# A change to a kernel

A Trainium2 kernel in raw Bass. Each change is traced through the code before it is run; then its result is given, and at the end why.

## The inputs

From the reference program:

~~~python
kernel_name = 'mk_early_fusion_d2_tok_img768_r4_c6d47e'
~~~

The reference program's inputs, by name, type and shape:

~~~text
x: float32 [32, 3, 96, 96]
txt: float32 [32, 32, 192]
L0_tok_ln_gamma: float32 [3840]
L0_tok_ln_beta: float32 [3840]
L0_tok_w: float32 [3840, 192]
L0_tok_b: float32 [192]
L0_attn_sp_w: float32 [16, 192]
L0_attn_sp_b: float32 [16]
L0_attn_in_w: float32 [576, 192]
L0_attn_in_b: float32 [576]
L0_attn_out_w: float32 [192, 192]
L0_attn_out_b: float32 [192]
L0_attn_qw: float32 []
L0_ffn_gate_weight: float32 [16, 192]
L0_ffn_Wg: float32 [16, 768, 192]
L0_ffn_Wu: float32 [16, 768, 192]
L0_ffn_Wd: float32 [16, 192, 768]
L0_ffn_Ws_g: float32 [384, 192]
L0_ffn_Ws_u: float32 [384, 192]
L0_ffn_Ws_d: float32 [192, 384]
L1_attn_W: float32 [4, 192, 192]
L1_attn_b: float32 [4, 192]
L1_attn_bn_gamma: float32 [4, 192]
L1_attn_bn_beta: float32 [4, 192]
L1_attn_bn_mean: float32 [4, 192]
L1_attn_bn_var: float32 [4, 192]
L1_ffn_P: float32 [8, 192, 16]
L1_ffn_C: float32 [8, 64, 16]
L1_ffn_W1: float32 [8, 64, 16, 32]
L1_ffn_b1: float32 [8, 64, 32]
L1_ffn_W2: float32 [8, 64, 32, 16]
L1_ffn_b2: float32 [8, 64, 16]
L1_ffn_G1: float32 [128, 64]
L1_ffn_g1b: float32 [64]
L1_ffn_G2: float32 [64, 192]
L1_ffn_g2b: float32 [192]
~~~

## The kernel

This version passes the check below. Parts that the changes do not touch are left out, as marked.

~~~python
from contextlib import ExitStack
import numpy as np
import concourse.bass as bass
from concourse import mybir
F32 = mybir.dt.float32
BF16 = mybir.dt.bfloat16
I32 = mybir.dt.int32
ALU = mybir.AluOpType
ACT = mybir.ActivationFunctionType
AX = mybir.AxisListType.X
ds = bass.ds
B, NI, NT, D = 32, 36, 32, 192
S = NI + NT
T = B * S
KD, DK = 2, 96
SL, NSL = 272, T // 272
BPS = SL // S
H, DH = 12, 16
HC = 3
# ... lines 20 to 22 left out
E, CAP, F, FS = 16, 272, 768, 384
SW = 91
ST = [SW, SW, CAP - 2 * SW]
FC, FSC = F // 128, FS // 128
SS, R, M, HH, G = 8, 16, 64, 32, 64
# ... lines 28 to 30 left out
BIG = 3.0e38
LN_EPS = 1e-5
def batches(ap):
    return ap.rearrange("p (b s) -> p b s", s=S)
def tokens_stage(nc, sb, ps, sem, dram, hT):
    with ExitStack() as st:
# ... lines 37 to 54 left out
        s_small, s_w, s_x, s_h = sem("t_small"), sem("t_w"), sem("t_x"), sem("t_h")
# ... lines 56 to 60 left out
        def _(sp):
# ... lines 62 to 67 left out
            sp.dma_start(hT[:], dram["h0"]).then_inc(s_h, 16)
# ... lines 69 to 72 left out
        def _(act):
# ... lines 74 to 77 left out
            act.wait_ge(s_h, 16)
            act.sem_inc(s_sq, 1)
            act.sem_inc(s_done, 1)
            with act.Fori(0, NPSL) as i:
                act.wait_ge(s_xc, i + 1)
                act.activation(xsq[:], xc[:], ACT.Square).then_inc(s_sq, 1)
# ... lines 84 to 86 left out
                for k in range(KD):
                    act.activation(
                        batches(hT[:, k, :])[:, ds(i * 8, 8), 0:NI],
                        tmp[:, k, :].rearrange("p (b s) -> p b s", s=NI),
                        ACT.Identity, bias=bias[:, k:k + 1]).then_inc(s_done, 1)
        @block.vector
        def _(dve):
            dve.wait_ge(s_small, 65)
            dve.wait_ge(s_w, 32)
            for k in range(5):
                if k:
                    dve.wait_ge(s_gw, NPC * k)
                for c in range(NPC):
# ... lines 100 to 102 left out
                    else:
                        dve.scalar_tensor_tensor(gw[:, c, :], w[:, c, k, :], gam[:, c, k:k + 1],
                                                 gw[:, c, :], ALU.mult, ALU.add).then_inc(s_gw, 1)
            dve.wait_ge(s_biasp, 1)
            dve.tensor_tensor(bias[:], p_bias[:], tb[:], ALU.add).then_inc(s_bias, 1)
# ... lines 108 to 124 left out
        def _(pe):
# ... lines 126 to 134 left out
            pe.sem_inc(s_out, 1)
# ... lines 136 to 153 left out
def layernorm_stage(nc, sb, ps, sem, dram, hT, xn, name, spent=None):
    with ExitStack() as st:
# ... lines 156 to 165 left out
        s_c, s_mean, s_cen, s_sq, s_var = (sem(name + x) for x in ("c", "mean", "cen", "sq", "var"))
        s_sd, s_rstd, s_spr, s_xn = (sem(name + x) for x in ("sd", "rstd", "spr", "xn"))
        block = st.enter_context(nc.Block())
        cols = [slice(j * SL, (j + 1) * SL) for j in range(NSL)]
# ... lines 170 to 182 left out
        def _(act):
            for j in range(NSL):
# ... lines 185 to 187 left out
                act.activation(sq[:, j % 2], xn[:, :, cols[j]], ACT.Square).then_inc(s_sq, 1)
# ... lines 189 to 192 left out
        def _(dve):
            for j in range(NSL):
                dve.wait_ge(s_mean, j + 1)
                dve.tensor_tensor(xn[:, :, cols[j]], hT[:, :, cols[j]],
# ... lines 197 to 200 left out
            for j in range(NSL):
                dve.wait_ge(s_spr, j + 1)
                dve.tensor_tensor(xn[:, :, cols[j]], xn[:, :, cols[j]],
# ... lines 204 to 206 left out
        def _(pe):
# ... lines 208 to 214 left out
            for j in range(NSL):
                if j >= 2:
                    pe.wait_ge(s_cen, j - 1)
                for k in range(KD):
                    mm = pe.matmul(p_mean[j % 2][:], mean_w[:], hT[:, k, cols[j]],
# ... lines 220 to 224 left out
            pe.wait_ge(s_rstd, 1)
            for j in range(NSL):
                if j >= 2:
# ... lines 228 to 234 stand in the diff
        bs = sb(st, "qs_b", [N, 3])
        row_w = sb(st, "qs_row_w", [N, 2 * NSL - 1])
        spread = sb(st, "qs_spread", [NSL, NSL, DK])
# ... lines 238 to 240 left out
        p_a = [ps(st, f"qs_p_a{j}", [N, SL]) for j in range(2)]
        p_b = [ps(st, f"qs_p_b{j}", [N, SL]) for j in range(2)]
        p_n = ps(st, "qs_p_n", [NSL, SL])
        p_s = [ps(st, f"qs_p_s{j}", [N, SL]) for j in range(2)]
        s_c, s_p, s_re, s_im, s_sq = (sem("qs_" + x) for x in ("c", "p", "re", "im", "sq"))
# ... lines 246 to 251 stand in the diff
            sp.dma_start(w[:], dram["sp_w"]).then_inc(s_c, 16)
            sp.dma_start(bs[:], dram["sp_b"]).then_inc(s_c, 16)
        @block.gpsimd
# ... lines 255 to 257 left out
            pool.memset(row_w[:, NSL - 1:NSL], 1.0).then_inc(s_c, 1)
        @block.scalar
        def _(act):
# ... lines 261 to 267 stand in the diff
                act.activation(sq[:, j % 2], p_a[j % 2][:], ACT.Square,
                               bias=bs[:, 0:1]).then_inc(s_sq, 1)
            act.wait_ge(s_n, NSL)
            act.activation(nrm[:], p_n[:], ACT.Sqrt).then_inc(s_nrm, 1)
        @block.vector
        def _(dve):
# ... lines 274 to 280 stand in the diff
            dve.wait_ge(s_inv, 1)
            dve.reciprocal(inv[:], inv[:]).then_inc(s_inv, 1)
            dve.wait_ge(s_re, NSL)
# ... lines 284 to 291 stand in the diff
            def squared_norm(j):
                pe.wait_ge(s_sq, j + 1)
                pe.matmul(p_n[:], row_w[:, NSL - 1 - j:2 * NSL - 1 - j], sq[:, j % 2],
                          start=(j == 0), stop=(j == NSL - 1)).then_inc(s_n, 1)
            pe.wait_ge(s_c, 50)
            for j in range(NSL):
# ... lines 298 to 300 left out
                for p, v in ((p_a, 0), (p_b, 1)):
                    for k in range(KD):
                        mm = pe.matmul(p[j % 2][:], w[:, k, v, :], xn[:, k, cols[j]],
# ... lines 304 to 308 left out
            pe.wait_ge(s_inv, 2)
            for j in range(NSL):
                if j >= 2:
# ... lines 312 to 318 stand in the diff
        w_qk = sb(st, "at_w_qk", [DK, KD, 2, HC, 128])
        b_qk = sb(st, "at_b_qk", [128, 2, HC])
        w_v = sb(st, "at_w_v", [DK, KD, D])
        b_v = sb(st, "at_b_v", [S, D])
        w_o = sb(st, "at_w_o", [DK, KD, D])
        b_o = sb(st, "at_b_o", [DK, KD])
        qw = sb(st, "at_qw", [128, 1])
        gate = sb(st, "at_gate", [128, 2])
# ... lines 327 to 356 stand in the diff
        p_out = p_b[0:DK, 0:KD * S].rearrange("p (k s) -> p k s", k=KD)
# ... lines 358 to 363 stand in the diff
        s_s1, s_max, s_mt, s_qm, s_s2, s_prob = n("s1"), n("max"), n("mt"), n("qm"), n("s2"), n("prob")
        s_pv, s_rden, s_ctx, s_q, s_rq, s_qout = n("pv"), n("rden"), n("ctx"), n("q"), n("rq"), n("qout")
        s_ct, s_ctxT, s_f, s_h = n("ct"), n("ctxT"), n("f"), n("h")
        block = st.enter_context(nc.Block())
        @block.sync
        def _(sp):
            for t, name in ((w_qk, "w_qk"), (b_qk, "b_qk"), (w_v, "w_v"), (b_v, "b_v"), (w_o, "w_o"),
                            (b_o, "b_o"), (qw, "qw"), (ident, "ident")):
                sp.dma_start(t[:], dram[name]).then_inc(s_c, 16)
        @block.gpsimd
        def _(pool):
            for j in range(2):
# ... lines 376 to 387 stand in the diff
                g, v, c = m // 6, m // HC % 2, m % HC
                act.wait_ge(s_proj, 12 * i + m + 1)
                act.activation(qk[g][v][:, c, :], p_proj[m % 2], ACT.Identity, bias=b_qk[:, v, c:c + 1],
                               scale=0.25 if v == 0 else 1.0).then_inc(s_qk, 1)
            def step(b, i):
                at, j = GB * i + b + 1, b % 2
                act.wait_ge(s_xt, at)
# ... lines 395 to 419 stand in the diff
            act.mul(w_o[:], w_o[:], gate[0:DK, 1:2]).then_inc(s_gate, 1)
            act.mul(b_o[:], b_o[:], gate[0:DK, 1:2]).then_inc(s_gate, 1)
            act.mul(b_qk[:, 0], b_qk[:, 0], 0.25).then_inc(s_gate, 1)
            act.wait_ge(s_gate, 7)
            with act.Fori(0, NB) as i:
                act.wait_ge(s_h, GB * i + 1)
                for m in range(12):
                    project(m, i)
                for b in range(GB):
                    step(b, i)
# ... lines 430 to 454 stand in the diff
                dve.reciprocal(rden[:], p_ctx[:, :, DH]).then_inc(s_rden, 1)
                dve.reciprocal(rq[:], p_q[:, D:D + 1]).then_inc(s_rq, 1)
                dve.wait_ge(s_rden, at)
                if b >= 2:
                    dve.wait_ge(s_ct, at - 2)
                dve.tensor_tensor(ctx[j][:].rearrange("p (h d) -> p h d", h=H), p_ctx[:, :, 0:DH],
                                  rden[:].unsqueeze(2).broadcast_to([S, H, DH]),
# ... lines 462 to 466 left out
            def add(b, i):
                at = GB * i + b + 1
                dve.wait_ge(s_f, at)
                for k in range(KD):
                    hb = hT[:, k, ds(i * GB * S + b * S, S)]
# ... lines 472 to 478 stand in the diff
            dve.sem_inc(s_gate, 1)
            dve.wait_ge(s_gate, 7)
            dve.sem_inc(s_h, 1)
# ... lines 482 to 489 stand in the diff
                normalise(GB - 1, i)
                add(GB - 1, i)
        @block.tensor
        def _(pe):
            def project(m, i):
                g, v, c = m // 6, m // HC % 2, m % HC
                if m >= 2:
                    pe.wait_ge(s_qk, 12 * i + m - 1)
                for k in range(KD):
# ... lines 499 to 516 stand in the diff
                if b >= 1:
                    pe.wait_ge(s_vaug, at - 1)
                for k in range(KD):
                    mm = pe.matmul(p_vx[:, 0, :], xg[:, g, k, mine], w_v[:, k, :], start=(k == 0),
                                   stop=(k == KD - 1))
# ... lines 522 to 533 stand in the diff
                pe.wait_ge(s_max, at)
                if b >= 2:
                    pe.wait_ge(s_h, at - 1)
                for c in range(HC):
                    mm = pe.transpose(maxT[:, c, :], nmax[j][:, c].rearrange("p g e -> p (g e)"),
                                      ident[0:S, 0:S])
                mm.then_inc(s_mt, 1)
            def shifted_scores(b, i):
# ... lines 542 to 548 stand in the diff
                pe.wait_ge(s_vaug, at)
# ... lines 550 to 556 stand in the diff
                pe.wait_ge(s_xtok, at)
                pe.matmul(p_q, fexp[j][:], xtok[j][:], start=True, stop=True).then_inc(s_q, 1)
# ... lines 559 to 567 stand in the diff
                pe.wait_ge(s_qout, at)
                pe.wait_ge(s_ctxT, at)
                for k in range(KD):
                    pe.matmul(p_out[:, k, :], qout[j][:, k * DK:(k + 1) * DK], ident_w[:],
                              start=True, stop=False)
                    for kk in range(KD):
# ... lines 574 to 581 stand in the diff
                for m in range(12):
                    project(m, i)
                pe.wait_ge(s_qk, 12 * i + 12)
                for b in range(GB):
# ... lines 586 to 593 stand in the diff
                    if b >= 1:
                        finish(b - 1, i)
                weigh(GB - 1, i)
                turn(GB - 1, i)
                pe.wait_ge(s_h, GB * (i + 1))
                finish(GB - 1, i)
def route_stage(nc, sb, ps, sem, dram, xn, score, thr):
    with ExitStack() as st:
# ... lines 602 to 608 left out
        ident = sb(st, "rt_ident", [128, 128])
# ... lines 610 to 614 left out
        sg = sb(st, "rt_sg", [128, FSC, SL])
        hid = sb(st, "rt_hid", [128, FSC, SL])
        yx = sb(st, "rt_yx", [S, 2, BPS, D])
# ... lines 618 to 623 left out
        s_c, s_logit, s_score = n("const"), n("logit"), n("score")
        s_cand, s_cnt, s_tot, s_keep, s_thr = n("cand"), n("cnt"), n("tot"), n("keep"), n("thr")
        s_xs, s_gu, s_sg, s_hid, s_yxp, s_yx, s_st = (n("xs"), n("gu"), n("sg"), n("hid"), n("yxp"),
                                                      n("yx"), n("stored"))
        rows = dram["rows"].rearrange("(i q p) d -> p i q d", p=S, q=BPS)
        y = dram["y"].rearrange("(i q p) d -> p i q d", p=S, q=BPS)
        block = st.enter_context(nc.Block())
        @block.sync
        def _(sp):
            for t, name in ((w_r, "w_r"), (same, "same"), (bit_i, "bit_i"), (bit_f, "bit_f"),
                            (w_g, "ws_g"), (w_u, "ws_u"), (w_d, "ws_d"), (ident, "ident")):
                sp.dma_start(t[:], dram[name]).then_inc(s_c, 16)
            sp.sem_inc(s_st, 16)
            with sp.Fori(0, NSL) as i:
                sp.wait_ge(s_yx, BPS * (i + 1))
                sp.dma_start(y[:, ds(i, 1)].squeeze(1), yx[:, 0]).then_inc(s_st, 16)
                sp.dma_start(rows[:, ds(i, 1)].squeeze(1), yx[:, 1]).then_inc(s_st, 16)
            sp.wait_ge(s_st, 16 + 32 * NSL)
        @block.gpsimd
        def _(pool):
            pool.memset(thr[:], 0).then_inc(s_thr, 1)
            pool.sem_inc(s_yxp, BPS)
            with pool.Fori(0, NSL) as i:
                pool.wait_ge(s_yxp, BPS * (i + 1))
                pool.tensor_copy(xs[:], xn[:, :, ds(i * SL, SL)]).then_inc(s_xs, 1)
        @block.scalar
        def _(act):
            act.wait_ge(s_logit, 1)
            act.activation(score[:], p_r[:], ACT.Sigmoid).then_inc(s_score, 1)
            with act.Fori(0, NSL) as i:
                for c in range(FSC):
                    act.wait_ge(s_gu, FSC * i + c + 1)
                    act.wait_ge(s_hid, FSC * i + 1)
                    act.activation(sg[:, c, :], p_g[c % 2][:], ACT.Silu).then_inc(s_sg, 1)
                act.wait_ge(s_st, 32 * i + 16)
                for q in range(BPS):
                    act.wait_ge(s_yxp, BPS * (i + 1) + q + 1)
                    act.copy(yx[:, :, q, :], p_yx[q % 2][:]).then_inc(s_yx, 1)
        @block.vector
        def _(dve):
            dve.sem_inc(s_hid, 1)
            dve.wait_ge(s_c, 8 * 16)
            dve.wait_ge(s_score, 1)
            with dve.Fori(0, NSL) as i:
                for b in range(4):
                    at = 4 * i + b + 1
                    dve.wait_ge(s_thr, at)
                    dve.tensor_tensor(cand[:], thr[:], bit_i[:, ds(4 * i + b, 1)],
# ... lines 672 to 675 left out
                    if b < FSC:
                        dve.wait_ge(s_sg, FSC * i + b + 1)
# ... lines 678 to 685 left out
        def _(pe):
# ... lines 687 to 696 left out
            with pe.Fori(0, NSL) as i:
# ... lines 698 to 707 left out
                for q in range(BPS):
                    mine = slice(q * S, (q + 1) * S)
                    if q >= 2:
                        pe.wait_ge(s_yx, BPS * i + q - 1)
# ... lines 712 to 719 left out
def compact_stage(nc, sb, ps, sem, dram, score, thr, index, weight):
    NBT = T // S
    V = 5
    with ExitStack() as st:
        ident = sb(st, "cp_ident", [128, 128])
# ... lines 725 to 755 left out
        s_c, s_d, s_cnt, s_p1, s_sel, s_p2, s_slot, s_pT = (n("const"), n("dve"), n("cnt"), n("p1"), n("sel"),
                                                            n("p2"), n("slot"), n("pT"))
# ... lines 758 to 769 left out
        def _(dve):
            done = [0]
            def step(ins):
                done[0] += 1
                ins.then_inc(s_d, 1)
# ... lines 775 to 787 left out
            dve.tensor_tensor(sel[:], above[:], equal[:], ALU.add).then_inc(s_sel, 1)
            dve.wait_ge(s_sel, 1)
            dve.tensor_tensor_scan(run[:], ones[:], sel[:], 0.0, ALU.mult, ALU.add).then_inc(s_sel, 1)
# ... lines 791 to 794 left out
            dve.tensor_scalar(sel[:], run[:], -1.0, None, ALU.add).then_inc(s_slot, 1)
# ... lines 796 to 818 left out
            dve.sem_inc(s_use, 1)
# ... lines 820 to 860 left out
def experts_stage(nc, sb, ps, sem, dram, index, weight):
    with ExitStack() as st:
        ident = sb(st, "ex_ident", [128, 128])
        rows = sb(st, "ex_rows", [SW, E, 3, D])
        w_gu = [sb(st, f"ex_w_gu{u}", [DK, KD, 2, F]) for u in range(2)]
        w_d = [sb(st, f"ex_w_d{u}", [128, FC, D]) for u in range(2)]
        mine = [sb(st, f"ex_mine{u}", [SW, 3, D]) for u in range(2)]
        wts = [sb(st, f"ex_wts{u}", [SW, 3]) for u in range(2)]
        xT = [sb(st, f"ex_xT{u}", [DK, KD, CAP]) for u in range(2)]
        sg = sb(st, "ex_sg", [128, 2, CAP])
# ... lines 871 to 877 left out
        s_c, s_got, s_w, s_mine = n("const"), [n("got0"), n("got1")], [n("w0"), n("w1")], n("mine")
        s_xp, s_x, s_gu, s_sg, s_hid = n("xp"), n("x"), n("gu"), n("sg"), n("hid")
# ... lines 880 to 882 left out
        def _(sp):
            sp.dma_start(ident[:], dram["ident"]).then_inc(s_c, 16)
            sp.sem_inc(s_yp, 6)
            with sp.Fori(0, E // 2) as i:
                for u in range(2):
                    sp.wait_ge(s_yp, 6 * i + 3 * (u + 1))
                    sp.dma_start(w_gu[u][:], dram["we_gu"][ds(2 * i + u, 1)].squeeze(0)).then_inc(s_w[u], 16)
                    sp.dma_start(w_d[u][:], dram["we_d"][ds(2 * i + u, 1)].squeeze(0)).then_inc(s_w[u], 16)
        @block.gpsimd
        def _(pool):
            pool.wait_ge(s_blank, 1)
            for e in range(E):
                if e >= 2:
                    pool.wait_ge(s_got[e % 2], 48 * (e // 2))
                for r in range(3):
                    pool.indirect_dma_start(
                        out=rows[0:ST[r], e, r, :], out_offset=None, in_=dram["rows"],
                        in_offset=bass.IndirectOffsetOnAxis(ap=index[0:ST[r], e, r:r + 1], axis=0),
                        bounds_check=T - 1).then_inc(s_got[e % 2], 16)
            pool.sem_inc(s_yo, 2)
            for e in range(E):
                pool.wait_ge(s_y, e + 1)
                if e >= 1:
                    pool.wait_ge(s_add, 48 * e)
                    pool.sem_inc(s_yo, 1)
                for r in range(3):
                    pool.indirect_dma_start(
                        out=dram["y"], in_=yo[e % 2][0:ST[r], r, :], in_offset=None,
                        out_offset=bass.IndirectOffsetOnAxis(ap=index[0:ST[r], e, r:r + 1], axis=0),
                        bounds_check=T - 1, compute_op=ALU.add).then_inc(s_add, 16)
            pool.wait_ge(s_add, 48 * E)
        @block.scalar
        def _(act):
            act.sem_inc(s_x, 2 * KD)
            with act.Fori(0, E // 2) as i:
                def load(u):
# ... lines 919 to 921 left out
                    act.copy(mine[u][:], rows[:, ds(e, 1)].squeeze(1)).then_inc(s_mine, 1)
                    act.copy(wts[u][:], weight[:, ds(e, 1)].squeeze(1)).then_inc(s_mine, 1)
                def turn(u):
                    e = 2 * i + u
                    for k in range(KD):
                        act.wait_ge(s_xp, 3 * KD * e + 3 * (k + 1) + 1)
                        act.copy(xT[u][:, k, :], p_x[k][:]).then_inc(s_x, 1)
                load(0)
                for u in range(2):
                    e = 2 * i + u
                    turn(u)
                    for f in range(FC):
# ... lines 934 to 937 left out
                        act.activation(sg[:, f % 2, :], p_g[f % 2][:], ACT.Silu).then_inc(s_sg, 1)
        @block.vector
        def _(dve):
            dve.memset(rows[:, :, 2, :], 0.0).then_inc(s_blank, 1)
            dve.sem_inc(s_hid, 2)
            dve.sem_inc(s_free, 2)
            with dve.Fori(0, E // 2) as i:
                for u in range(2):
                    e = 2 * i + u
                    for f in range(FC):
                        dve.wait_ge(s_sg, FC * e + f + 1)
# ... lines 949 to 956 left out
                    dve.sem_inc(s_y, 1)
        @block.tensor
        def _(pe):
            pe.wait_ge(s_c, 16)
            pe.sem_inc(s_xp, 1)
            with pe.Fori(0, E // 2) as i:
                for u in range(2):
                    e = 2 * i + u
                    pe.wait_ge(s_mine, 4 * i + 2 * (u + 1))
                    for k in range(KD):
                        pe.wait_ge(s_x, KD * e + k + 3)
                        for r in range(3):
                            pe.transpose(p_x[k][:, r * SW:r * SW + ST[r]],
                                         mine[u][0:ST[r], r, k * DK:(k + 1) * DK],
                                         ident[0:ST[r], 0:ST[r]]).then_inc(s_xp, 1)
# ... lines 972 to 987 left out
def merge_stage(nc, sb, ps, sem, dram, hT):
    NBT = T // S
    with ExitStack() as st:
        ident = sb(st, "mg_ident", [128, 128])
        rows = sb(st, "mg_rows", [S, NBT, D])
        now = [sb(st, f"mg_now{j}", [S, D]) for j in range(2)]
        p_t = [ps(st, f"mg_p_t{j}", [DK, KD, S]) for j in range(2)]
        s_in, s_now, s_p, s_h = (sem("mg_" + x) for x in ("in", "now", "p", "h"))
# ... lines 996 to 1026 left out
def spikes_stage(nc, sb, ps, sem, dram, hT, xn):
    with ExitStack() as st:
# ... lines 1029 to 1047 left out
        s_c, s_sd, s_par, s_xg, s_qp, s_q, s_kvp, s_kv = (n("const"), n("sd"), n("par"), n("xg"), n("qp"),
                                                          n("q"), n("kvp"), n("kv"))
        s_ktp, s_kt, s_xap, s_xa, s_op, s_o, s_h = (n("ktp"), n("kt"), n("xap"), n("xa"), n("op"), n("o"),
# ... lines 1051 to 1117 left out
        def _(pe):
# ... lines 1119 to 1128 left out
            with pe.Fori(0, NSL) as i:
# ... lines 1130 to 1151 left out
                pe.wait_ge(s_xa, BPS * (i + 1) + 1)
# ... lines 1153 to 1160 left out
def lookup_stage(nc, sb, ps, sem, dram, xn, zmov, w1mov):
    HT = T // 2
    with ExitStack() as st:
        w_p = sb(st, "lk_w_p", [DK, KD, SS * R])
        keys = sb(st, "lk_keys", [SS * R, SS * M])
        ident = sb(st, "lk_ident", [128, 128])
# ... lines 1167 to 1186 left out
        p_s = [ps(st, f"lk_p_s{j}", [128, SS * M]) for j in range(2)]
        p_t = [ps(st, f"lk_p_t{j}", [96, SS, 128], BF16) for j in range(4)]
        n = lambda x: sem("lk_" + x)
        s_c, s_w1, s_v, s_pz, s_z, s_split = n("const"), n("w1"), n("v"), n("pz"), n("z"), n("split")
# ... lines 1191 to 1230 left out
        def _(pool):
# ... lines 1232 to 1234 left out
            pool.sem_inc(s_sp, 1)
            def work(tiles, before):
                for j, at in tiles:
                    pool.wait_ge(s_sp, at)
                    pool.tensor_copy(zt[:], z[:, ds((at - 1) * 128, 128)]).then_inc(s_zt, 1)
# ... lines 1240 to 1253 left out
        def _(act):
            for j in range(NSL):
                act.wait_ge(s_pz, j + 1)
                act.copy(z[:, j * SL:(j + 1) * SL], p_z[j % 2][:]).then_inc(s_z, 1)
            act.sem_inc(s_w, 2)
            act.sem_inc(s_tp, 2)
            act.sem_inc(s_out[0], 16)
            act.sem_inc(s_out[1], 16)
            def work(tiles, before):
                for j, at in tiles:
                    act.wait_ge(s_sp, at + 1)
                    act.wait_ge(s_w, at)
                    act.copy(sc[j][:].rearrange("p s m -> p (s m)"), p_s[j][:]).then_inc(s_sc, 1)
                for j, at in tiles:
                    act.wait_ge(s_dif, at)
                    act.activation(ex[j][:], ex[j][:], ACT.Exp).then_inc(s_ex, 1)
                for j, at in before:
                    act.wait_ge(s_tp, at + 2)
                    act.wait_ge(s_out[j], (at + 1 - j) * 8)
                    act.copy(wT[j][:, 0:SS, :], p_t[2 * j][:]).then_inc(s_ta, 1)
# ... lines 1274 to 1278 left out
                for j, at in tiles:
                    act.wait_ge(s_r0, at)
                    act.copy(wp[j][:, :, 1, :], rest[j][:]).then_inc(s_p1, 1)
            pairs(act, work)
        @block.vector
        def _(dve):
            done = [0]
            def step(ins):
                done[0] += 1
                ins.then_inc(s_v, 1)
                dve.wait_ge(s_v, done[0])
            def split(parts, x, r, s_all):
# ... lines 1291 to 1294 left out
                dve.sem_inc(s_all, 1)
# ... lines 1296 to 1303 left out
            dve.sem_inc(s_td, 2)
            def work(tiles, before):
                for j, at in tiles:
                    dve.wait_ge(s_sc, at)
                    dve.memset(gate[:, 2 * j:2 * j + 1], 0.0)
                    for s in range(SS):
                        ins = dve.max(best[j][:, s, :], sc[j][:, s, :])
                    ins.then_inc(s_rank, 1)
# ... lines 1312 to 1316 left out
                    for s in range(SS):
                        ins = dve.match_replace(marked[j][:, s, :], best[j][:, s, :], sc[j][:, s, :], -BIG)
                    ins.then_inc(s_rank, 1)
                for j, at in before:
                    dve.wait_ge(s_ta, at)
                    dve.tensor_copy(wT[j][:, SS:2 * SS, :], p_t[2 * j + 1][:]).then_inc(s_td, 1)
                for j, at in tiles:
# ... lines 1324 to 1328 left out
                    dve.tensor_reduce(den[j][:], ex[j][:], AX, ALU.add).then_inc(s_norm, 1)
# ... lines 1330 to 1336 left out
        def _(pe):
# ... lines 1338 to 1346 left out
            def work(tiles, before):
                for j, at in tiles:
                    pe.wait_ge(s_zt, at)
                    pe.wait_ge(s_w, at)
                    pe.matmul(p_s[j][:], zt[:], keys[:], start=True, stop=True).then_inc(s_sp, 1)
# ... lines 1352 to 1359 left out
def mixture_stage(nc, sb, ps, sem, dram, hT, zmov, w1mov, out):
    NC = SS * 16
    CG = 4
    with ExitStack() as st:
# ... lines 1364 to 1384 left out
        s_c, s_b, s_wt = n("const"), n("b"), [n(f"wt{s}") for s in range(SS)]
# ... lines 1386 to 1391 left out
        def _(sp):
# ... lines 1393 to 1398 left out
            with sp.Fori(1, NX) as i:
                for s in range(SS):
                    sp.wait_ge(s_quad, NC // 4 * (i - 1) + 4 * s + 6)
                    sp.dma_start(wts[:, 2 * s:2 * s + 2, :],
                                 dram["wt"][:, 2 * s:2 * s + 2, ds(i * XSTEP, XW)]).then_inc(s_wt[s], 16)
        @block.gpsimd
        def _(pool):
            pool.sem_inc(s_stored, 1)
            with pool.Fori(0, NX) as i:
                pool.wait_ge(s_res, KD * (i + 1) + 2)
                pool.dma_start(out[:, :, ds(i * XSTEP, XW)], res[:]).then_inc(s_out, 16)
                pool.wait_ge(s_out, 16 * (i + 1))
                pool.sem_inc(s_stored, 1)
        @block.scalar
        def _(act):
            act.wait_ge(s_c, 7 * 16)
            act.sem_inc(s_g, 3)
            act.sem_inc(s_gg, 1)
            with act.Fori(0, NX) as i:
                def collect(s):
                    act.wait_ge(s_quad, NC // 4 * i + 4 * s + 4 + 2)
                    act.wait_ge(s_pg, SS * i + s + 1)
                    act.copy(comb[s % 2][:], p_c[:]).then_inc(s_comb, 1)
# ... lines 1422 to 1432 left out
        def _(dve):
# ... lines 1434 to 1441 left out
            dve.sem_inc(s_hw, CG)
            dve.sem_inc(s_res, KD)
            with dve.Fori(0, NX) as i:
# ... lines 1445 to 1450 left out
                for k in range(KD):
                    dve.wait_ge(s_p2, KD * i + k + 3)
                    dve.scalar_tensor_tensor(res[:, k, :], p_res[k][0:DK, :], g2b[:, k:k + 1],
                                             hT[:, k, ds(i * XSTEP, XW)], ALU.add, ALU.add).then_inc(s_res, 1)
        @block.tensor
        def _(pe):
            pe.wait_ge(s_c, 7 * 16)
            pe.wait_ge(s_b, 6)
            pe.sem_inc(s_quad, 2)
            pe.sem_inc(s_pg, 2)
            pe.sem_inc(s_p2, KD)
            with pe.Fori(0, NX) as i:
# ... lines 1463 to 1484 left out
                def hidden(m):
                    pe.wait_ge(s_g, NC * i + m + 1)
                    pe.matmul(p_h[m % 3][:], w1mov[:, m // 16, m % 16 * 128:(m % 16 + 1) * 128],
                              zmov[:, m // 16, ds(i * XSTEP, XW)], start=True, stop=True).then_inc(s_ph, 1)
# ... lines 1489 to 1508 left out
def fusion_program(nc, dram, out):
    with ExitStack() as ctx:
        def sb(st, name, shape, dt=F32):
            return st.enter_context(nc.sbuf_tensor(name, shape, dt))
        def ps(st, name, shape, dt=F32):
            return st.enter_context(nc.psum_tensor(name, shape, dt))
# ... lines 1515 to 1519 left out
        hT = sb(ctx, "hT", [DK, KD, T])
        dram["rows"] = nc.dram_tensor("rows", (T, D), F32, kind="Internal").ap()
        dram["y"] = nc.dram_tensor("y", (T, D), F32, kind="Internal").ap()
        dram["wt"] = nc.dram_tensor("wt", (96, 2 * SS, T), BF16, kind="Internal").ap()
        halves = ctx.enter_context(ExitStack())
# ... lines 1525 to 1534 stand in the diff
            index, weight = sb(st, "index", [SW, E, 3], I32), sb(st, "weight", [SW, E, 3])
            with ExitStack() as search:
                xn = sb(search, "xn2", [DK, KD, T])
                score, thr = sb(search, "score", [128, SL]), sb(search, "thr", [128, 1], I32)
                layernorm_stage(nc, sb, ps, sem, dram, hT, xn, "ln2_")
                route_stage(nc, sb, ps, sem, dram, xn, score, thr)
                compact_stage(nc, sb, ps, sem, dram, score, thr, index, weight)
            experts_stage(nc, sb, ps, sem, dram, index, weight)
        merge_stage(nc, sb, ps, sem, dram, hT)
        with ExitStack() as st:
            xn = sb(st, "xn3", [DK, KD, T])
            layernorm_stage(nc, sb, ps, sem, dram, hT, xn, "ln3_", spent)
            spikes_stage(nc, sb, ps, sem, dram, hT, xn)
        with ExitStack() as st:
            zmov, w1mov = sb(st, "zmov", [KZ, SS, T], BF16), sb(st, "w1mov", [KZ, SS, M * HH], BF16)
            with ExitStack() as look:
                xn = sb(look, "xn4", [DK, KD, T])
                layernorm_stage(nc, sb, ps, sem, dram, hT, xn, "ln4_")
                lookup_stage(nc, sb, ps, sem, dram, xn, zmov, w1mov)
            mixture_stage(nc, sb, ps, sem, dram, hT, zmov, w1mov, out)
# ... lines 1555 to 1571 left out
def _feature_major(w):
    return np.ascontiguousarray(w.T.reshape(KD, DK, -1).transpose(1, 0, 2))
def _columns(v):
    return np.ascontiguousarray(v.reshape(KD, DK).T)
def layouts(a):
# ... lines 1577 to 1590 left out
    pl["cnt"] = np.repeat(count.reshape(NPC, PC).T[:, :, None], PC, 2)
    pl["tok_b"] = _columns(a["L0_tok_b"])
    h0 = np.zeros((D, B, S), np.float32)
    h0[:, :, NI:] = a["txt"].transpose(2, 0, 1)
    pl["h0"] = h0.reshape(KD, DK, T).transpose(1, 0, 2)
# ... lines 1596 to 1598 left out
def layer0(a, pl):
# ... lines 1600 to 1604 left out
    def heads(rows, fill):
        rest = np.zeros((H, 16) + rows.shape[1:], rows.dtype)
        rest[:, 0] = fill
        return np.concatenate([rows.reshape((H, DH) + rows.shape[1:]), rest], 1).reshape(
            (HC, 128) + rows.shape[1:])
    wq, wk = heads(w[0:D], 0), heads(w[D:2 * D], 0)
    wqk = np.stack([wq, wk]).reshape(2, HC, 128, KD, DK)
    pl["w_qk"] = wqk.transpose(4, 3, 0, 1, 2)
    pl["b_qk"] = np.stack([heads(b[0:D], 0), heads(b[D:2 * D], 1)]).transpose(2, 0, 1)
# ... lines 1614 to 1672 left out
    dram = {k[3:]: nc.dram_tensor(k, v.shape, mybir.dt.from_np(v.dtype), kind="ExternalInput").ap()
            for k, v in arrays.items()}
# ... lines 1675 to 1679 left out
~~~

## The check

Each version is built for the chip and then run in the instruction-level simulator with its race detector on. The run must end, and the outputs must be finite and agree with the reference within bounds. A version can fail by a data race, a semaphore race, a deadlock, NaN or inf, wrong values, a read of memory that it has not written, or a refusal by the build. The simulator fills memory that was never written with NaN and refuses most reads of bytes that still belong to an earlier tile. The race detector takes semaphore waits and drains, with what follows from them, as order. Queue order serves between TensorE's matmuls and transposes, except in the row-tile case below; on another engine it does not order a compute instruction's write after an earlier compute instruction's read, whatever the distance. It also counts as data races, when nothing orders them, two engines on one PSUM bank and 32-partition quadrant, reads included; two matmuls from different row tiles of one tiling mode into one bank and quadrant; and two Pool instructions in which different Q7 cores both read or both write the same 16 partitions, the cores being counted from each operand's start partition. A wait on an engine's compute instruction covers its earlier compute instructions. Most reads of SBUF or PSUM bytes last written under another tensor's name are refused, padding included.

## Change 1, to the kernel above

~~~diff
--- before.py
+++ after.py
@@ -228,7 +228,7 @@
                     pe.wait_ge(s_xn, j - 1)
                 pe.matmul(p_rstd[j % 2][:], spread[:, j, :], rstd[:],
                           start=True, stop=True).then_inc(s_spr, 1)
-def qstate_stage(nc, sb, ps, sem, dram, xn, st_re, st_im):
+def qstate_stage(nc, sb, ps, sem, dram, xn, state):
     N = 16
     with ExitStack() as st:
         w = sb(st, "qs_w", [DK, KD, 2, N])
@@ -246,6 +246,7 @@
         s_n, s_nrm, s_inv, s_spr, s_q = (sem("qs_" + x) for x in ("n", "nrm", "inv", "spr", "q"))
         block = st.enter_context(nc.Block())
         cols = [slice(j * SL, (j + 1) * SL) for j in range(NSL)]
+        mine = [slice(j * BPS, (j + 1) * BPS) for j in range(NSL)]
         @block.sync
         def _(sp):
             sp.dma_start(spread[:], dram["spread"]).then_inc(s_c, 16)
@@ -261,7 +262,7 @@
             act.wait_ge(s_c, 50)
             for j in range(NSL):
                 act.wait_ge(s_p, j + 1)
-                act.activation(st_re[:, cols[j]], p_a[j % 2][:], ACT.Identity,
+                act.activation(state[:, mine[j], 0], batches(p_a[j % 2][:]), ACT.Identity,
                                bias=bs[:, 0:1]).then_inc(s_re, 1)
                 if j >= 2:
                     act.wait_ge(s_n, j - 1)
@@ -274,7 +275,7 @@
             dve.wait_ge(s_c, 50)
             for j in range(NSL):
                 dve.wait_ge(s_p, j + 1)
-                dve.tensor_scalar(st_im[:, cols[j]], p_b[j % 2][:], bs[:, 1:2], bs[:, 2:3],
+                dve.tensor_scalar(state[:, mine[j], 1], batches(p_b[j % 2][:]), bs[:, 1:2], bs[:, 2:3],
                                   ALU.add, ALU.mult).then_inc(s_im, 1)
             dve.wait_ge(s_nrm, 1)
             dve.tensor_scalar(inv[:], nrm[:], 1e-8, None, ALU.add).then_inc(s_inv, 1)
@@ -284,8 +285,8 @@
             dve.wait_ge(s_im, NSL)
             for j in range(NSL):
                 dve.wait_ge(s_spr, j + 1)
-                for v in (st_re, st_im):
-                    dve.tensor_tensor(v[:, cols[j]], v[:, cols[j]], p_s[j % 2][:],
+                for v in range(2):
+                    dve.tensor_tensor(state[:, mine[j], v], state[:, mine[j], v], batches(p_s[j % 2][:]),
                                       ALU.mult).then_inc(s_q, 1)
         @block.tensor
         def _(pe):
@@ -312,7 +313,7 @@
                     pe.wait_ge(s_q, 2 * (j - 1))
                 pe.matmul(p_s[j % 2][:], spread[:, j, 0:N], inv[:],
                           start=True, stop=True).then_inc(s_spr, 1)
-def attention_stage(nc, sb, ps, sem, dram, hT, xn, st_re, st_im):
+def attention_stage(nc, sb, ps, sem, dram, hT, xn, state):
     GB = 2 * BPS
     NB = NSL // 2
     with ExitStack() as st:
@@ -327,30 +328,31 @@
         ident = sb(st, "at_ident", [128, 128])
         ident_w = sb(st, "at_ident_w", [S, S])
         xg = sb(st, "at_xg", [DK, 2, KD, SL])
-        sg = sb(st, "at_sg", [16, 2, SL])
+        sg = sb(st, "at_sg", [16, GB, S])
         qk = [[sb(st, f"at_qk{g}{v}", [128, HC, SL]) for v in range(2)] for g in range(2)]
         vaug = [sb(st, f"at_vaug{j}", [S, H, DH + 1]) for j in range(2)]
         xtok = [sb(st, f"at_xtok{j}", [S, D + 1]) for j in range(2)]
         fsq = sb(st, "at_fsq", [S, 2, S])
         fid = sb(st, "at_fid", [S, S])
         fexp = [sb(st, f"at_fexp{j}", [S, S]) for j in range(2)]
+        kbd = [sb(st, f"at_kbd{j}", [128, HC, 4, S]) for j in range(2)]
+        qbd = [sb(st, f"at_qbd{j}", [128, HC, 4, S]) for j in range(2)]
         nmax = [sb(st, f"at_nmax{j}", [S, HC, 4, 32]) for j in range(2)]
-        qm = [sb(st, f"at_qm{j}", [128, HC, S]) for j in range(2)]
-        prob = [sb(st, f"at_prob{j}", [S, 4, HC, S]) for j in range(2)]
+        prob = [sb(st, f"at_prob{j}", [S, HC, 4, S]) for j in range(2)]
         rden = sb(st, "at_rden", [S, H])
         ctx = [sb(st, f"at_ctx{j}", [S, D]) for j in range(2)]
         rq = sb(st, "at_rq", [S, 1])
         qout = [sb(st, f"at_qout{j}", [S, D]) for j in range(2)]
         ctxT = [sb(st, f"at_ctxT{j}", [DK, KD, S]) for j in range(2)]
-        p_s = ps(st, "at_p_s", [S, 4, 512])
+        p_s = ps(st, "at_p_s", [S, HC, 512])
         p_vx = ps(st, "at_p_vx", [S, 2, D])
         p_a = ps(st, "at_p_a", [128, 512])
         p_b = ps(st, "at_p_b", [128, 512])
+        p_t = ps(st, "at_p_t", [DK, KD, S])
         p_co = ps(st, "at_p_co", [S, 512])
-        scores = p_s[:, :, 0:HC * S].rearrange("p g (c s) -> p g c s", c=HC)
+        scores = p_s[:, :, 0:4 * S].rearrange("p c (g s) -> p c g s", g=4)
         maxT = p_b[:, 0:HC * S].rearrange("p (c s) -> p c s", c=HC)
-        overlap = p_a[0:S, 0:2 * S].rearrange("p (v s) -> p v s", v=2)
-        p_ctxT = p_a[0:DK, 0:KD * S].rearrange("p (k s) -> p k s", k=KD)
+        overlap = p_a[0:S, 0:2 * S]
         p_ctx = p_co[:, 0:H * (DH + 1)].rearrange("p (h d) -> p h d", h=H)
         p_q = p_co[:, 204:204 + D + 1]
         p_proj = [p_a[:, 0:SL], p_b[:, 0:SL]]
@@ -358,6 +360,7 @@
         n = lambda x: sem("at_" + x)
         s_c, s_gate = n("const"), n("gate")
         s_xg, s_sg = n("xg"), n("sg")
+        s_kbd = n("kbd")
         s_proj, s_qk = n("proj"), n("qk")
         s_vaug, s_xt, s_xtok = n("vaug"), n("xt"), n("xtok")
         s_ov, s_fsq, s_fid, s_fexp = n("ov"), n("fsq"), n("fid"), n("fexp")
@@ -376,12 +379,26 @@
                 pool.memset(vaug[j][:], 1.0).then_inc(s_c, 1)
                 pool.memset(xtok[j][:], 1.0).then_inc(s_c, 1)
                 pool.memset(nmax[j][:], 0.0).then_inc(s_c, 1)
+                pool.memset(kbd[j][:], 0.0).then_inc(s_c, 1)
+                pool.memset(qbd[j][:], 0.0).then_inc(s_c, 1)
+            pool.wait_ge(s_c, 8 * 16 + 10)
             with pool.Fori(0, NB) as i:
-                pool.wait_ge(s_h, GB * i + 1)
+                pool.wait_ge(s_ov, GB * i + 1)
                 for g in range(2):
                     pool.tensor_copy(xg[:, g], xn[:, :, ds(i * 2 * SL + g * SL, SL)]).then_inc(s_xg, 1)
-                pool.tensor_copy(sg[:], st_re[:, ds(i * 2 * SL, 2 * SL)].rearrange(
-                    "p (g t) -> p g t", g=2)).then_inc(s_sg, 1)
+                pool.tensor_copy(sg[:], state[:, ds(i * GB, GB), 0, :]).then_inc(s_sg, 1)
+                pool.wait_ge(s_sg, i + 1)
+                for b in range(GB):
+                    mine = slice((b % BPS) * S, (b % BPS + 1) * S)
+                    if b % BPS == 0:
+                        pool.wait_ge(s_qk, 12 * i + 6 * (b // BPS + 1))
+                    if b >= 2:
+                        pool.wait_ge(s_s1, GB * i + b - 1)
+                    for r in range(4):
+                        rows = slice(32 * r, 32 * r + 32)
+                        ins = pool.tensor_copy(kbd[b % 2][rows, :, r, :], qk[b // BPS][1][rows, :, mine])
+                    ins.then_inc(s_kbd, 1)
+                pool.wait_ge(s_kbd, GB * (i + 1))
         @block.scalar
         def _(act):
             def project(m, i):
@@ -395,25 +412,25 @@
                 if b >= 2:
                     act.wait_ge(s_q, at - 2)
                 act.copy(xtok[j][:, 0:D], p_vx[:, 1, :]).then_inc(s_xtok, 1)
-                act.wait_ge(s_ov, at)
+                act.wait_ge(s_ov, at + 1)
                 if b >= 1:
                     act.wait_ge(s_fid, at - 1)
-                act.activation(fsq[:], overlap, ACT.Square).then_inc(s_fsq, 1)
+                act.activation(fsq[:].rearrange("p v s -> p (v s)"), overlap, ACT.Square).then_inc(s_fsq, 1)
                 if b >= 1:
                     turn(b - 1, i)
-                act.wait_ge(s_fid, at)
-                act.activation(fexp[j][:], fid[:], ACT.Exp).then_inc(s_fexp, 1)
                 act.wait_ge(s_s2, at)
                 if b >= 2:
                     act.wait_ge(s_pv, at - 2)
                 act.activation(prob[j][:], scores, ACT.Exp).then_inc(s_prob, 1)
+                act.wait_ge(s_fid, at)
+                act.activation(fexp[j][:], fid[:], ACT.Exp).then_inc(s_fexp, 1)
             def turn(b, i):
                 at, j = GB * i + b + 1, b % 2
                 act.wait_ge(s_ct, at)
                 if b >= 2:
                     act.wait_ge(s_f, at - 2)
-                act.copy(ctxT[j][:], p_ctxT).then_inc(s_ctxT, 1)
-            act.wait_ge(s_c, 8 * 16 + 6)
+                act.copy(ctxT[j][:], p_t[:]).then_inc(s_ctxT, 1)
+            act.wait_ge(s_c, 8 * 16 + 10)
             act.activation(gate[:, 0:1], qw[:], ACT.Sigmoid).then_inc(s_gate, 1)
             act.wait_ge(s_gate, 3)
             act.mul(ident_w[:], ident[0:S, 0:S], gate[0:S, 0:1]).then_inc(s_gate, 1)
@@ -430,25 +447,26 @@
                 turn(GB - 1, i)
         @block.vector
         def _(dve):
+            def maxima(b, i):
+                dve.wait_ge(s_s1, GB * i + b + 1)
+                dve.tensor_reduce(nmax[b % 2][:, :, :, DH], scores, AX, ALU.max, negate=True).then_inc(s_max, 1)
             def step(b, i):
                 at, j, g = GB * i + b + 1, b % 2, b // BPS
                 mine = slice((b % BPS) * S, (b % BPS + 1) * S)
-                dve.wait_ge(s_s1, at)
-                dve.tensor_reduce(nmax[j][:, :, :, DH].rearrange("p c g -> p g c"), scores, AX, ALU.max,
-                                  negate=True).then_inc(s_max, 1)
+                dve.wait_ge(s_mt, at)
+                if b >= 2:
+                    dve.wait_ge(s_s2, at - 2)
+                for r in range(4):
+                    rows = slice(32 * r, 32 * r + 32)
+                    ins = dve.tensor_tensor(qbd[j][rows, :, r, :], maxT[rows], qk[g][0][rows, :, mine], ALU.add)
+                ins.then_inc(s_qm, 1)
                 dve.wait_ge(s_xtok, at)
                 if b >= 2:
                     dve.wait_ge(s_pv, at - 2)
                 dve.tensor_tensor(vaug[j][:, :, 0:DH], p_vx[:, 0, :].rearrange("p (h d) -> p h d", h=H),
                                   b_v[:].rearrange("p (h d) -> p h d", h=H), ALU.add).then_inc(s_vaug, 1)
                 dve.wait_ge(s_fsq, at)
-                if b >= 1:
-                    dve.wait_ge(s_fexp, at - 1)
                 dve.tensor_tensor(fid[:], fsq[:, 0], fsq[:, 1], ALU.add).then_inc(s_fid, 1)
-                dve.wait_ge(s_mt, at)
-                if b >= 2:
-                    dve.wait_ge(s_s2, at - 2)
-                dve.tensor_tensor(qm[j][:], maxT, qk[g][0][:, :, mine], ALU.add).then_inc(s_qm, 1)
             def normalise(b, i):
                 at, j = GB * i + b + 1, b % 2
                 dve.wait_ge(s_q, at)
@@ -472,7 +490,7 @@
                     ins = dve.scalar_tensor_tensor(hb, p_out[:, k, :], b_o[:, k:k + 1], hb,
                                                    ALU.add, ALU.add)
                 ins.then_inc(s_h, 1)
-            dve.wait_ge(s_c, 8 * 16 + 6)
+            dve.wait_ge(s_c, 8 * 16 + 10)
             dve.wait_ge(s_gate, 1)
             dve.tensor_scalar(gate[:, 1:2], gate[:, 0:1], -1.0, 1.0, ALU.mult, ALU.add).then_inc(s_gate, 1)
             dve.wait_ge(s_gate, 2)
@@ -482,8 +500,10 @@
             with dve.Fori(0, NB) as i:
                 dve.wait_ge(s_qk, 12 * i + 12)
                 for b in range(GB):
+                    maxima(b, i)
                     if b >= 1:
                         normalise(b - 1, i)
+                        dve.wait_ge(s_fexp, GB * i + b)
                     step(b, i)
                     if b >= 1:
                         add(b - 1, i)
@@ -499,18 +519,18 @@
                     mm = pe.matmul(p_proj[m % 2], w_qk[:, k, v, c, :], xg[:, g, k, :], start=(k == 0),
                                    stop=(k == KD - 1))
                 mm.then_inc(s_proj, 1)
-            def heads(lhs, rhs, out):
+            def heads(lhs, rhs):
                 for c in range(HC):
-                    for r in range(4):
-                        mm = pe.matmul(out[:, r, c, :], lhs[32 * r:32 * r + 32, c], rhs[32 * r:32 * r + 32, c],
-                                       start=True, stop=True)
+                    mm = pe.matmul(p_s[:, c, 0:4 * S], lhs[:, c], rhs[:, c].rearrange("p g s -> p (g s)"),
+                                   start=True, stop=True)
                 return mm
             def first(b, i):
                 at, g = GB * i + b + 1, b // BPS
                 mine = slice((b % BPS) * S, (b % BPS + 1) * S)
                 if b >= 1:
                     pe.wait_ge(s_prob, at - 1)
-                heads(qk[g][0][:, :, mine], qk[g][1][:, :, mine], scores).then_inc(s_s1, 1)
+                pe.wait_ge(s_kbd, at)
+                heads(qk[g][0][:, :, mine], kbd[b % 2]).then_inc(s_s1, 1)
             def local(b, i):
                 at, g = GB * i + b + 1, b // BPS
                 mine = slice((b % BPS) * S, (b % BPS + 1) * S)
@@ -522,12 +542,10 @@
                 for k in range(KD):
                     mm = pe.transpose(p_vx[:, 1, k * DK:(k + 1) * DK], xg[:, g, k, mine], ident[0:DK, 0:DK])
                 mm.then_inc(s_xt, 1)
-                if b >= 2:
-                    pe.wait_ge(s_ctxT, at - 2)
-                for v, s in ((0, st_re), (1, st_im)):
-                    mm = pe.matmul(overlap[:, v, :], sg[:, g, mine], s[:, ds(i * GB * S + b * S, S)],
-                                   start=True, stop=True)
-                mm.then_inc(s_ov, 1)
+                if b >= 1:
+                    pe.wait_ge(s_fsq, at - 1)
+                pe.matmul(overlap, sg[:, b], state[:, ds(i * GB + b, 1)].rearrange("p b v s -> p (b v s)"),
+                          start=True, stop=True).then_inc(s_ov, 1)
             def second(b, i):
                 at, j, g = GB * i + b + 1, b % 2, b // BPS
                 mine = slice((b % BPS) * S, (b % BPS + 1) * S)
@@ -542,7 +560,7 @@
                 at, j, g = GB * i + b + 1, b % 2, b // BPS
                 mine = slice((b % BPS) * S, (b % BPS + 1) * S)
                 pe.wait_ge(s_qm, at)
-                heads(qk[g][1][:, :, mine], qm[j], scores).then_inc(s_s2, 1)
+                heads(qk[g][1][:, :, mine], qbd[j]).then_inc(s_s2, 1)
             def weigh(b, i):
                 at, j = GB * i + b + 1, b % 2
                 pe.wait_ge(s_prob, at)
@@ -550,7 +568,7 @@
                 if b >= 1:
                     pe.wait_ge(s_qout, at - 1)
                 for h in range(H):
-                    mm = pe.matmul(p_ctx[:, h, :], prob[j][:, h % 4, h // 4, :], vaug[j][:, h, :],
+                    mm = pe.matmul(p_ctx[:, h, :], prob[j][:, h // 4, h % 4, :], vaug[j][:, h, :],
                                    start=True, stop=True)
                 mm.then_inc(s_pv, 1)
                 pe.wait_ge(s_fexp, at)
@@ -559,9 +577,10 @@
             def turn(b, i):
                 at, j = GB * i + b + 1, b % 2
                 pe.wait_ge(s_ctx, at)
-                pe.wait_ge(s_fsq, at + 1 if b < GB - 1 else at)
-                for k in range(KD):
-                    mm = pe.transpose(p_ctxT[:, k, :], ctx[j][:, k * DK:(k + 1) * DK], ident[0:S, 0:S])
+                if b >= 1:
+                    pe.wait_ge(s_ctxT, at - 1)
+                for k in range(KD):
+                    mm = pe.transpose(p_t[:, k, :], ctx[j][:, k * DK:(k + 1) * DK], ident[0:S, 0:S])
                 mm.then_inc(s_ct, 1)
             def finish(b, i):
                 at, j = GB * i + b + 1, b % 2
@@ -574,8 +593,9 @@
                         mm = pe.matmul(p_out[:, k, :], w_o[:, kk, k * DK:(k + 1) * DK], ctxT[j][:, kk, :],
                                        start=False, stop=(kk == KD - 1))
                 mm.then_inc(s_f, 1)
-            pe.wait_ge(s_c, 8 * 16 + 6)
+            pe.wait_ge(s_c, 8 * 16 + 10)
             pe.wait_ge(s_gate, 7)
+            pe.sem_inc(s_ov, 1)
             with pe.Fori(0, NB) as i:
                 pe.wait_ge(s_xg, 2 * i + 2)
                 pe.wait_ge(s_sg, i + 1)
@@ -586,8 +606,8 @@
                     first(b, i)
                     if b >= 1:
                         weigh(b - 1, i)
+                    second(b, i)
                     local(b, i)
-                    second(b, i)
                     if b >= 1:
                         turn(b - 1, i)
                     shifted_scores(b, i)
@@ -1525,10 +1545,10 @@
         tokens_stage(nc, sb, ps, sem, dram, hT)
         with ExitStack() as st:
             xn = sb(st, "xn1", [DK, KD, T])
-            st_re, st_im = sb(st, "st_re", [DH, T]), sb(st, "st_im", [DH, T])
+            state = sb(st, "state", [16, B, 2, S])
             layernorm_stage(nc, sb, ps, sem, dram, hT, xn, "ln1_")
-            qstate_stage(nc, sb, ps, sem, dram, xn, st_re, st_im)
-            attention_stage(nc, sb, ps, sem, dram, hT, xn, st_re, st_im)
+            qstate_stage(nc, sb, ps, sem, dram, xn, state)
+            attention_stage(nc, sb, ps, sem, dram, hT, xn, state)
         halves.close()
         spent = range(min(ids), max(ids) + 1)
         with ExitStack() as st:
~~~

### Trace

1. Hunks in order.
   - qstate signature: `st_re, st_im` become one `state`.
   - `mine` slices batches, BPS = 4 per j.
   - ScalarE and VectorE evacuations write `state[:, mine[j], 0/1]`; normalisation works on `state[:, mine[j], v]`.
   - attention signature: takes `state`.
   - Buffers: `sg` [16, 8, 68]; new `kbd`, `qbd`; `qm` gone; `prob`, `scores` reordered; `p_s` 3 banks; new `p_t`; `overlap` flat in `p_a`; `p_ctxT` gone.
   - Semaphores: new `s_kbd`.
   - Pool: more memsets; the loop waits on `s_ov` in place of `s_h`; `kbd` copies.
   - ScalarE: `s_ov` offset by one, exp order swapped, `turn` reads `p_t`.
   - VectorE: `maxima` split off, `qbd` per row group, `s_fexp` wait moved.
   - TensorE: `heads` as three full matmuls, `s_kbd` wait, one overlap matmul, `p_t` transposes, `pe.sem_inc(s_ov, 1)`, `second` before `local`.
   - Program: allocates `state` [16, 32, 2, 68].

2. Constants: S = 68, SL = 272, BPS = 4, NSL = 8, GB = 8, NB = 4. qstate: `batches(p_a[j % 2][:])` is [16, 4, 68], as is `state[:, mine[j], 0]`. Trips j = 0, 3, 7 write batches 0–3, 12–15, 28–31, so all 32 are written before use. VectorE takes one PSUM input plus one SBUF input in the multiply. Legal.

3. PSUM: does the attention stage still fit? `p_s` 3 × 512 fp32 is 3 banks; `p_vx` 2 × 192 × 4 = 1536 bytes is 1; `p_a`, `p_b`, `p_t`, `p_co` are 1 each. The sum is 8 of 8. Each `heads` output is 4 × 68 = 272 fp32, inside one bank. SBUF growth is `kbd` and `qbd` 13056 bytes less `qm` 1632; `state` equals the two removed tensors (17408 bytes). The full total is not formed here.

4. Constant semaphore `s_c`: 8 DMAs × 16 = 128, memsets 5 × 2 = 10, so 138 is the full count everywhere it is awaited. The zeros of `kbd` and `qbd` are in place before any row-group write.

5. Pool cores: the `kbd` memset spans 128 partitions, while the r = 1 copy starts at partition 32, so different cores write the same rows. `pool.wait_ge(s_c, 8 * 16 + 10)` orders that pair. `pool.wait_ge(s_sg, i + 1)` separates the xg and sg copies from the `kbd` copies, and `pool.wait_ge(s_kbd, GB * (i + 1))` separates them from the next trip. These waits are what the Trainium skill's GPSIMD page asks for, since consecutive Pool instructions do not form a barrier between cores.

6. `kbd` data. Trip i = 0, b = 0 waits `s_qk` ≥ 6 (m = 0..5, g = 0); b = 4 waits 12. At b = 2, `s_s1` ≥ 1 frees slot 0; at b = 7, `s_s1` ≥ 6 frees slot 1 from b = 5. Across trips, `s_ov` ≥ 9 follows `first(7)` on TensorE, so both slots are free. TensorE reads after `pe.wait_ge(s_kbd, at)`. Closed.

7. `qbd`: four writes, rows 32r, group r, off-diagonal zeros intact, so the full-K contraction gives per-head scores. Reuse waits `s_s2` ≥ at − 2; at b = 0 the `s_qk` wait carries the previous trip's completion. Head h = 4c + r matches `prob[j][:, h // 4, h % 4, :]`.

8. Deadlock? TensorE b = 1: `first` needs `s_prob` 1, then `weigh(0)` needs `s_vaug` 1 and `s_fexp` 1, both in step 0 of the other engines. `maxima(1)` runs before `normalise(0)`, so `second(1)` gets `s_max`; `turn(0)` needs `s_ctx` from `normalise(0)`. Pool starts with `s_ov` = 1 from `pe.sem_inc(s_ov, 1)`. ScalarE at b waits `s_ov` ≥ at + 1, reached by `local(b)`. No cycle.

9. Moved wait: does `s_ov` cover everything that the removed `pool.wait_ge(s_h, GB * i + 1)` gave? For xg and sg refilling at i = 1, `s_ov` ≥ 9 means `local(7)` of trip 0 ended, the last reader of both. That part is covered.

10. The old wait also held TensorE: Pool's xg copies came after `s_h` ≥ 9, and TensorE begins a trip at `pe.wait_ge(s_xg, 2 * i + 2)`. The value 9 is the initial 1 plus eight `add` increments, so it meant `add(7, 0)` was over. With the new wait, `s_xg` = 4 and `s_sg` = 2 can be reached while TensorE is still in `shifted_scores(7)`, `weigh(7)` or `finish(7)`.

11. What does TensorE write next? After `finish(7, 0)` come the two waits, then `project(0, 1)` into `p_proj[0] = p_a` and `project(1, 1)` into `p_proj[1] = p_b`. `if m >= 2` spares both the `s_qk` wait. For `p_a`, the last reader is `fsq` of b = 7; VectorE's step 7 waited for it before `add(6)`, and `pe.wait_ge(s_h, GB * (i + 1))` (8) covers `add(6)`. So m = 0 is ordered.

12. For `p_b`: `p_out = p_b[0:DK, 0:KD * S]` is written by `finish(7, 0)` and read by VectorE's `add(7, 0)`, after `dve.wait_ge(s_f, at)` with at = 8. TensorE's wait of 8 reaches only `add(6)`; the value 9 is awaited by ScalarE alone, `act.wait_ge(s_h, GB * i + 1)`.

13. Does ScalarE's wait hold m = 1? It delays `s_qk` 13, which TensorE first awaits at m = 2 (12 + 2 − 1 = 13). m = 1 writes `p_b` ahead of that. Pool's remaining waits at the trip start, `s_kbd` ≥ 8 and `s_ov` ≥ 9, do not depend on `add(7)` either. Nothing orders the `project(1, 1)` write after the `add(7, 0)` read, both on `p_b` partitions 0–95 at columns 0–135. The Trainium skill's PSUM page states that TensorE writing and VectorE reading one bank and quadrant together is a collision. The same opening recurs at trips 2 and 3.

14. Other places, briefly: `p_t` reuse waits `s_ctxT` at − 1; `overlap` reuse waits `s_fsq` at − 1; `fid` reuse waits `s_fexp`. The qk overwrite at trip 1 sits behind ScalarE's `s_h` wait, which follows `s_kbd` through TensorE. These hold.

15. Weighing: no build refusal or hang appears in the printed lines. The unordered `p_b` write against the `add(7, 0)` read exists on every schedule, at the first trip boundary, so a data race report is the expected failure. Wrong values could follow from the same overlap but would come later than the detector.

Verdict before the run: it fails with a data race (chance of passing: 4 in 100).

### Result

The version failed with a data race.

~~~text
PsumBankConflict: PSUM bank conflict (core 0): DVE READ(at_p_b) and the earlier PE WRITE(at_p_b) both use PSUM bank 5, partitions 0-31, and nothing orders them: the earlier instruction is PE instruction #604 and engine DVE is only synchronized with PE instructions through #600.
Prior Instruction I-1391 :  PE Matmult out=[dt.float32@at_p_b_set:[[512, 128], [1, 272]]] in=[dt.float32@at_xg_set+272:[[1088, 96], [1, 272]], dt.float32@at_w_qk_set+896:[[1536, 96], [1, 128]]] start_tensor_calc=False stop_tensor_calc=True tile_size=(128, 128) tile_position=(0, 0)  update:S[at_proj]++1
Current Instruction I-1360 : DVE TensorScalarPtr out=[dt.float32@hT_set:R[DVE_tmp_1358][[4352, 96], [1, 68]]] in=[dt.float32@at_p_b_set:[[512, 96], [1, 68]], dt.float32@at_b_o_set:[[2, 96], [1, 1]], dt.float32@hT_set:R[DVE_tmp_1358][[4352, 96], [1, 68]]] op0=AluOpType.add reverse0=False op1=AluOpType.add reverse1=False apply_transpose=False is_tensor_scalar_addr=False is_scalar_tensor_tensor=True is_tensor_tensor_scan=False negate_second_output=False 
~~~

## Trying a fix

Steps 12 and 13 found this fault: PE #604, `tile_position=(0, 0)` with 272 columns into `at_p_b`, is the next trip's `project(1, i)`; the DVE read is `add(7)`. TensorE itself needs `s_h` at `GB * i + 1` before projecting, leaving Pool's early refill intact.

~~~diff
--- before.py
+++ after.py
@@ -598,4 +598,5 @@
             pe.sem_inc(s_ov, 1)
             with pe.Fori(0, NB) as i:
+                pe.wait_ge(s_h, GB * i + 1)
                 pe.wait_ge(s_xg, 2 * i + 2)
                 pe.wait_ge(s_sg, i + 1)
~~~

The count is 1 at trip 0, from `dve.sem_inc(s_h, 1)`, and 9 at trip 1, which only `add(7, 0)` completes, so both projections follow the read. No cycle arises: `finish(7)` precedes the wait on TensorE, and `add(7)` needs nothing later. Pool's early copies remain guarded by `s_ov`, and the qk reuse by ScalarE's own `s_h` wait. The risk left is a fault hidden behind this one; the build has already passed. Chance of passing: 88 in 100.

The patched version passed the check.

The run confirms that TensorE's own `s_h` wait closes the reported order and that no other fault shows; it was not run on a chip. The patch cures the fault and keeps Pool's early refill. It gives up the overlap of `project(0, i)` with `add(7)` of the trip before, which step 11 found safe. A wait inside `project`, at m = 1, would guard `p_b` alone; no run tested that place.

## Why change 1 failed

TensorE and VectorE may not access one PSUM bank and quadrant with nothing to keep them apart. The check's rule and the Trainium skill's PSUM page both ask for that. Here the write must also come after the read, since `project(1, i)` overwrites the columns that `add(7)` reads. Before the change it was inherited: Pool waited on `s_h` before copying xg, and TensorE opened the trip with its wait on `s_xg`. A chip can be harmed too: the page reports an error and mostly wrong reads when this pair meets in time, and a write that lands before the read replaces columns 0–135, the unread output.

The trace in hindsight. Steps 10 to 13 decided it, and they hold: the lost wait for 9, the remaining wait for 8, and m = 1 escaping the `s_qk` wait. The message agrees on the buffer and both engines. Recounted in buffer order, `p_s` fills banks 0 to 2, `p_vx` bank 3 and `p_a` bank 4, so `p_b` is bank 5 of the eight. The patched version passes, so the space that step 3 left open suffices, and its run shows nothing against steps 5 and 8 on the Pool cores and deadlock. The last sentence of step 5 is too broad: no Pool copy here reads what another Pool instruction wrote, and what the check asks for is order where two cores both read or both write the same partitions and where two Pool instructions write the same bytes, as the memset and the copies do in `kbd`. The trace named no second fault, and none appeared.

To carry over. When a wait on a refilling engine is relaxed to an earlier event, check which other engines inherited order from it through the refill's semaphore, and follow each one's first accesses of the next trip to memory that the last trip may still be using, PSUM banks included.
